# A change to a kernel

A Trainium2 kernel in Tile for eight cores. Each change is traced through the code before it is run; then its result is given, and at the end why.

## The inputs

From the reference program:

~~~python
kernel_name = 'mk_pixart_seq_d2_seqx_r2_33bc91'
~~~

The reference program's inputs, by name, type and shape, before any split over the cores:

~~~text
x: bfloat16 [8, 512, 512]
ctx_1024: bfloat16 [8, 77, 512]
cond_1024: bfloat16 [8, 512]
L0_xcond_Wq: bfloat16 [512, 512]
L0_xcond_bq: bfloat16 [512]
L0_xcond_Wkv: bfloat16 [512, 1024]
L0_xcond_bkv: bfloat16 [1024]
L0_xcond_Wp: bfloat16 [512, 512]
L0_xcond_bp: bfloat16 [512]
L0_xcond_Wss_q: bfloat16 [512, 1024]
L0_xcond_bss_q: bfloat16 [1024]
L0_xcond_Wss_kv: bfloat16 [512, 1024]
L0_xcond_bss_kv: bfloat16 [1024]
L1_xcond_W_mod: bfloat16 [512, 3072]
L1_xcond_b_mod: bfloat16 [3072]
L1_xcond_W_qkv: bfloat16 [512, 1536]
L1_xcond_b_qkv: bfloat16 [1536]
L1_xcond_W_proj: bfloat16 [512, 512]
L1_xcond_b_proj: bfloat16 [512]
L1_xcond_W_qc: bfloat16 [512, 512]
L1_xcond_b_qc: bfloat16 [512]
L1_xcond_W_kvc: bfloat16 [512, 1024]
L1_xcond_b_kvc: bfloat16 [1024]
L1_xcond_W_cproj: bfloat16 [512, 512]
L1_xcond_b_cproj: bfloat16 [512]
L1_xcond_W_mlp1: bfloat16 [512, 2048]
L1_xcond_b_mlp1: bfloat16 [2048]
L1_xcond_W_mlp2: bfloat16 [2048, 512]
L1_xcond_b_mlp2: bfloat16 [512]
~~~

## The kernel

This version passes the check below.

~~~python
from concourse import mybir
import concourse.bass as bass
from concourse.masks import make_identity
from concourse.kernels.custom_comms.mesh import tile_mesh_alltoall_device, tile_mesh_allgather_device
F32 = mybir.dt.float32
BF = mybir.dt.bfloat16
AF = mybir.ActivationFunctionType
ALU = mybir.AluOpType
ALL = ("core_a", "core_b", "hbm")
GROUPS = [list(range(8))]
SCALE = 32 ** -0.5
def input_shard_spec():
    return {
        "x": (ALL, None, None),
        "ctx_1024": (ALL, None, None),
        "L0_xcond_Wss_q": (None, ALL),
        "L0_xcond_Wss_kv": (None, ALL),
        "L1_xcond_W_mod": (None, ALL),
    }
def run(*gens):
    for g in gens:
        for _ in g:
            pass
def interleave(a, na, b, nb):
    ia = ib = 0
    la = lb = True
    while la or lb:
        if la and (not lb or ia * nb <= ib * na):
            ia += 1
            la = next(a, StopIteration) is not StopIteration
        else:
            ib += 1
            lb = next(b, StopIteration) is not StopIteration
def take(gen, n):
    for _ in range(n):
        if next(gen, StopIteration) is StopIteration:
            return
        yield
def kernel(tc, ins, outs):
    with (
        tc.tile_pool(name="wt", bufs=1) as wt,
        tc.tile_pool(name="act", bufs=1) as act,
        tc.tile_pool(name="small", bufs=3) as sm,
        tc.tile_pool(name="pS", bufs=2, space=bass.MemoryType.PSUM) as pS,
        tc.tile_pool(name="pA", bufs=2, space=bass.MemoryType.PSUM) as pA,
    ):
        build(tc, tc.nc, ins, outs, wt, act, sm, pS, pA)
def build(tc, nc, ins, outs, wt, act, sm, pS, pA):
    V, S, G, T = nc.vector, nc.scalar, nc.gpsimd, nc.tensor
    def psA(shape=(128, 512), dt=F32, th="a"):
        return pA.tile(list(shape), dt, name="ps" + th, tag=th)
    def after(ld, ev):
        tc.add_manual_dep(ld.ins, ev.ins.name,
                          mybir.DependencyInfo(mybir.DependencyClass.Sync, mybir.DependencyReason.DATA), reason="load order")
    def urgent(gen, offset):
        while True:
            with tc.high_priority(offset=offset):
                if next(gen, StopIteration) is StopIteration:
                    return
            yield
    phase = tc.block(schedule_with_timeline_sim=True)
    phase.__enter__()
    W = {}
    def slot(name, shape):
        r, c = ins[name].shape
        n = 1
        for d in shape[1:]:
            n *= d
        t = wt.tile([128, r // 128 * c], BF, name="w_" + name)
        v = t[:, 0:n]
        if len(shape) == 3:
            v = v.rearrange("p (a b) -> p a b", b=shape[2])
        return v
    def loadw(name, q=nc.sync, gate=None):
        r, c = ins[name].shape
        t = slot(name, [128, r // 128, c])
        W[name] = t
        ld = q.dma_start(t, ins[name].rearrange("(k p) c -> p k c", p=128))
        if gate is not None:
            after(ld, gate)
        return t
    def order(later, earlier):
        tc.add_manual_dep(later.ins, earlier.ins.name,
                          mybir.DependencyInfo(mybir.DependencyClass.NoSync, mybir.DependencyReason.SCHED_ONLY),
                          reason="issue order")
    warm = act.tile([128, 1], F32, name="warm")
    V.memset(warm[:], 0.0)
    S.activation(warm[:], warm[:], AF.Exp)
    cond = act.tile([8, 512], BF, name="cond")
    nc.sync.dma_start(cond[:], ins["cond_1024"][:, :])
    wmod = loadw("L1_xcond_W_mod")
    wssq = loadw("L0_xcond_Wss_q")
    wsskv = loadw("L0_xcond_Wss_kv")
    ctx = act.tile([77, 512], BF, name="ctx")
    nc.sync.dma_start(ctx[:], ins["ctx_1024"][0])
    brows = [act.tile([24, 128], BF, name="brow0"), act.tile([68, 128], BF, name="brow1")]
    boff = {}
    def loadb(names, i, q, gate=None):
        o = 0
        for n in names:
            c = ins[n].shape[0] // 128
            ld = q.dma_start(brows[i][o:o + c, :], ins[n][:].rearrange("(c p) -> c p", p=128))
            if gate is not None:
                order(ld, gate)
            boff[n] = (i, o)
            o += c
    xin = [act.tile([128, 2, 512], BF, name="xin%d" % i) for i in range(2)]
    for i in range(2):
        nc.sync.dma_start(xin[i][:], ins["x"][0, 256 * i:256 * i + 256].rearrange("(t p) c -> p t c", p=128))
    ident = act.tile([128, 128], BF, name="ident")
    make_identity(nc, ident[:])
    mhalf = act.tile([128, 2], F32, name="mhalf")
    G.memset(mhalf[:], -0.5)
    ones = act.tile([128, 128], BF, name="ones")
    G.memset(ones[:], 1.0)
    loadb(["L0_xcond_bss_q", "L0_xcond_bss_kv", "L0_xcond_bq", "L1_xcond_b_qc"], 0, nc.gpsimd)
    cps = psA((128, 32), BF)
    for j in range(4):
        T.transpose(cps[:, j * 8:(j + 1) * 8], cond[:, j * 128:(j + 1) * 128], ident[0:8, 0:8])
    ce = act.tile([128, 32], F32, name="ce")
    ce_exp = S.activation(ce[:], cps[:], AF.Exp, scale=-1.0)
    loadb(["L0_xcond_bkv", "L1_xcond_b_mod", "L1_xcond_b_qkv", "L1_xcond_b_kvc", "L1_xcond_b_mlp1"], 1, nc.scalar, ce_exp)
    V.tensor_scalar_add(ce[:], ce[:], 1.0)
    V.reciprocal(ce[:], ce[:])
    cs = act.tile([128, 32], BF, name="cs")
    silu = V.tensor_tensor(out=cs[:], in0=cps[:], in1=ce[:], op=ALU.mult)
    mps = psA((128, 5, 8))
    for i in range(5):
        for k in range(4):
            w = (wssq[:, k, :], wsskv[:, k, :], wmod[:, k, 0:128], wmod[:, k, 128:256], wmod[:, k, 256:384])[i]
            lastm = T.matmul(mps[:, i, :], w, cs[:, k * 8:(k + 1) * 8], start=(k == 0), stop=(k == 3))
    msend = act.tile([128, 8, 5], F32, name="msend")
    sent = V.tensor_copy(msend[:].rearrange("p s i -> p i s"), mps[:])
    mrecv = act.tile([128, 8, 5], F32, name="mrecv")
    tile_mesh_alltoall_device(tc, mrecv[:], msend[:], replica_groups=GROUPS)
    loadw("L0_xcond_Wkv", gate=sent)
    loadw("L0_xcond_Wq", gate=sent)
    bb = {}
    def loadbb(n):
        bb[n] = act.tile([128, 512], BF, name="bb_" + n)
        after(nc.sync.dma_start(bb[n][:], ins[n][:].partition_broadcast(128)), sent)
    loadbb("L0_xcond_bp")
    loadw("L0_xcond_Wp", gate=sent)
    loadw("L1_xcond_W_qkv", gate=sent)
    loadbb("L1_xcond_b_proj")
    loadw("L1_xcond_W_proj", gate=sent)
    loadw("L1_xcond_W_kvc", gate=sent)
    loadw("L1_xcond_W_qc", gate=sent)
    loadbb("L1_xcond_b_cproj")
    loadw("L1_xcond_W_cproj", gate=sent)
    loadw("L1_xcond_W_mlp1", gate=sent)
    loadbb("L1_xcond_b_mlp2")
    loadw("L1_xcond_W_mlp2", gate=sent)
    wps = psA((128, 512), F32, "b")
    for k in range(24):
        wm = T.matmul(wps[:, 0:256], ones[:], wmod[:, 1, 0:256], start=True, stop=True)
        if k == 0:
            order(wm, lastm)
    bcols = [None, None]
    def bias_columns(i):
        n = brows[i].shape[0]
        ps = psA((128, n), BF)
        T.transpose(ps[:], brows[i][:], ident[0:n, 0:n])
        bcols[i] = act.tile([128, n], F32, name="bcol%d" % i)
        V.tensor_copy(bcols[i][:], ps[:])
    def bc(n, j, w=1):
        i, o = boff[n]
        return bcols[i][:, o + j:o + j + w]
    def evac(out, ps, eng, sc=None, bi=None):
        if eng == "v":
            if sc is None and bi is None:
                V.tensor_copy(out, ps)
            elif sc is None:
                V.tensor_scalar_add(out, ps, bi)
            else:
                V.tensor_scalar(out=out, in0=ps, scalar1=sc, scalar2=bi, op0=ALU.mult, op1=ALU.add)
        else:
            if bi is None:
                S.copy(out, ps)
            elif sc is None:
                S.activation(out, ps, AF.Identity, bias=bi)
            else:
                S.activation(out, ps, AF.Identity, bias=bi, scale=sc)
    def ln(xts, P, eps, outs_, late=None):
        n = len(xts)
        mv = sm.tile([128, n, 2], F32, name="mv%d" % n)
        for t in range(n):
            st = sm.tile([128, 6], F32, name="st")
            bn = V.bn_stats(st[:P], xts[t])
            if late is not None:
                order(bn, late)
            V.bn_aggr(mv[:P, t, :], st[:P])
        rs = sm.tile([128, n], F32, name="rs%d" % n)
        V.tensor_scalar_add(rs[:P], mv[:P, :, 1], eps)
        G.tensor_tensor(out=rs[:P], in0=rs[:P], in1=mhalf[:P, 0:n], op=ALU.pow)
        for t in range(n):
            V.tensor_scalar(out=outs_[t], in0=xts[t], scalar1=mv[:P, t, 0:1], scalar2=rs[:P, t:t + 1],
                            op0=ALU.subtract, op1=ALU.mult)
    def transposed(h, nt, P, name, engs, th, sc=None, bi=None, bufs=1):
        o = act.tile([128, 4, nt * P], BF, name=name, bufs=bufs)
        for j in range(4):
            ps = psA((128, nt * P), BF, th)
            for t in range(nt):
                T.transpose(ps[:, t * P:(t + 1) * P], h[:P, t, j * 128:(j + 1) * 128], ident[:P, :P])
            evac(o[:, j, :], ps[:], engs[j % len(engs)], sc and sc(j), bi and bi(j))
        return o
    def proj_T(w, c0, src, n, bias, out, engs, th, js=range(4)):
        for j in js:
            ps = psA((128, n), F32, th)
            for k in range(4):
                T.matmul(ps[:], w[:, k, c0 + j * 128:c0 + (j + 1) * 128], src[:, k, :], start=(k == 0), stop=(k == 3))
            evac(out[:, j, :], ps[:], engs[j % len(engs)], None, bias(j))
            yield
    def value_tile(name, kts):
        o = act.tile([128, kts, 16, 33], BF, name=name)
        G.memset(o[:, :, :, 32:33], 1.0)
        return o
    def values(w, c0, src, t, P, o, kt, eng, th):
        ps = psA((128, 512), F32, th)
        for k in range(4):
            T.matmul(ps[:P], src[:, k, t * P:(t + 1) * P], w[:, k, c0:c0 + 512], start=(k == 0), stop=(k == 3))
        evac(o[:P, kt, :, 0:32], ps[:P].rearrange("p (h d) -> p h d", d=32), eng)
    def half_tile(name, bufs=2):
        return act.tile([128, 4, 256], BF, name=name, bufs=bufs)
    inv = act.tile([128, 6, 4, 8], F32, name="inv")
    class Attention:
        def __init__(self, n, qT, kT, va, kts, P, vbias, engs, th, safe):
            self.n, self.qT, self.kT, self.va, self.kts, self.P = n, qT, kT, va, kts, P
            self.vbias, self.engs, self.th, self.safe = vbias, engs, th, safe
            self.pt = {}
            self.aT = half_tile("aT", 3)
            self.after = None
        def pt_tile(self, g, pr, k0, w):
            self.pt[g, pr, k0] = act.tile([128, 2, w, 256], BF, name="PT%d" % w, bufs=14 if w == 2 else 6)
            return self.pt[g, pr, k0]
        def weights(self, g, pr, k0):
            P, w = self.P, min(self.kts, 2)
            PT = self.pt_tile(g, pr, k0, w)
            s = pS.tile([128, 2, 2, 256], F32, name="s")
            for kk in range(w):
                for i in range(2):
                    h = pr * 2 + i
                    self.score = T.matmul(s[:P, i, kk, :], self.kT[32 * h:32 * h + 32, g, (k0 + kk) * P:(k0 + kk + 1) * P],
                             self.qT[32 * h:32 * h + 32, g, :], start=True, stop=True)
            self.last = S.activation(PT[:P], s[:P, :, 0:w, :], AF.Exp, scale=SCALE)
            if self.after is not None:
                order(self.last, self.after)
                self.after = None
        def weights_safe(self, g, pr):
            P, w, n = self.P, min(self.kts, 2), self.P * self.kts
            PTs = [self.pt_tile(g, pr, k0, w) for k0 in range(0, self.kts, 2)]
            for i in range(2):
                h = pr * 2 + i
                for qi in range(2):
                    s = pS.tile([128, 512], F32, name="s")
                    T.matmul(s[:, 0:n], self.qT[32 * h:32 * h + 32, g, qi * 128:(qi + 1) * 128],
                             self.kT[32 * h:32 * h + 32, g, 0:n], start=True, stop=True)
                    m = sm.tile([128, 1], F32, name="m")
                    V.reduce_max(m[:], s[:, 0:n], axis=mybir.AxisListType.X)
                    V.tensor_scalar_mul(m[:], m[:], -SCALE)
                    pq = act.tile([128, 512], BF, name="yo1", bufs=2)
                    S.activation(pq[:, 0:n], s[:, 0:n], AF.Exp, scale=SCALE, bias=m[:])
                    for kt in range(self.kts):
                        ps = psA((128, 128), BF, self.th)
                        T.transpose(ps[:P], pq[:, kt * P:(kt + 1) * P], ident[:])
                        V.tensor_copy(PTs[kt // 2][:P, i, kt % 2, qi * 128:(qi + 1) * 128], ps[:P])
        def weigh(self, g, pr):
            P = self.P
            if pr == 0:
                self.av = psA((128, 2, 4, 33), F32, self.th)
            av = self.av
            for i in range(2):
                for qi in range(2):
                    for kt in range(self.kts):
                        mm = T.matmul(av[:, qi, 2 * pr + i, :], self.pt[g, pr, kt // 2 * 2][:P, i, kt % 2, qi * 128:(qi + 1) * 128],
                                 self.va[:P, kt, 4 * g + 2 * pr + i, :], start=(kt == 0), stop=(kt == self.kts - 1))
                        if i + qi + kt == 0 and not self.safe:
                            order(mm, self.score)
            if pr == 1:
                r = inv[:, self.n, g, :].rearrange("p (q h) -> p q h", q=2)
                V.reciprocal(r, av[:, :, :, 32])
                ob = sm.tile([128, 2, 128], BF, name="ob")
                V.tensor_tensor(out=ob[:].rearrange("p q (h d) -> p q h d", d=32), in0=av[:, :, :, 0:32],
                                in1=r.unsqueeze(3).to_broadcast([128, 2, 4, 32]), op=ALU.mult)
                ps = psA((128, 256), BF, self.th)
                for qi in range(2):
                    T.transpose(ps[:, qi * 128:(qi + 1) * 128], ob[:, qi, :], ident[:])
                evac(self.aT[:, g, :], ps[:], self.engs[g % len(self.engs)], None, self.vbias(g))
        def early(self, k0):
            for g in range(4):
                for pr in range(2):
                    self.weights(g, pr, k0)
                    yield
        def rest(self, k0s):
            prev = None
            for g in range(4):
                for pr in range(2):
                    if self.safe:
                        self.weights_safe(g, pr)
                    else:
                        for k0 in k0s:
                            self.weights(g, pr, k0)
                    yield
                    if prev is not None:
                        self.weigh(*prev)
                        yield
                    prev = (g, pr)
            self.weigh(*prev)
            yield
    marks = {}
    def post(aT, w, bias, xin_, x, hx, th, acts, eps=1e-6):
        for t in range(2):
            ps = psA((128, 512), F32, th)
            T.matmul(ps[:], ident[:], bias[:], start=True, stop=False)
            for k in range(4):
                T.matmul(ps[:], aT[:, k, t * 128:(t + 1) * 128], w[:, k, :], start=False, stop=(k == 3))
            rs = sm.tile([128, 1], F32, name="rs", bufs=6)
            if acts:
                ssum = sm.tile([128, 1], F32, name="sum")
                nm = sm.tile([128, 1], F32, name="nm", bufs=6)
                ssq = sm.tile([128, 1], F32, name="ssq")
                V.scalar_tensor_tensor(out=x[:, t, :], in0=ps[:], scalar=1.0, in1=xin_[:, t, :], op0=ALU.mult, op1=ALU.add,
                                       accum_out=ssum[:])
                V.tensor_scalar_mul(nm[:], ssum[:], -1.0 / 512)
                junk = act.tile([128, 512], BF, name="junk")
                S.activation(junk[:], x[:, t, :], AF.Square, bias=nm[:], accum_out=ssq[:])
                V.tensor_scalar(out=rs[:], in0=ssq[:], scalar1=1.0 / 512, scalar2=eps, op0=ALU.mult, op1=ALU.add)
            else:
                V.tensor_tensor(out=x[:, t, :], in0=ps[:], in1=xin_[:, t, :], op=ALU.add)
                mv = sm.tile([128, 2], F32, name="mv", bufs=6)
                st = sm.tile([128, 6], F32, name="st")
                V.bn_stats(st[:], x[:, t, :])
                V.bn_aggr(mv[:], st[:])
                V.tensor_scalar_add(rs[:], mv[:, 1:2], eps)
                nm = sm.tile([128, 1], F32, name="nm", bufs=6)
                V.tensor_scalar_mul(nm[:], mv[:, 0:1], -1.0)
            marks["pow"] = G.tensor_tensor(out=rs[:], in0=rs[:], in1=mhalf[:, 0:1], op=ALU.pow)
            marks["norm%d" % t] = (V, G)[t].tensor_scalar(out=hx[:, t, :], in0=x[:, t, :], scalar1=nm[:], scalar2=rs[:],
                                                          op0=ALU.add, op1=ALU.mult)
            yield
    mod_kv = act.tile([128, 8], F32, name="mod_kv")
    mod_q = act.tile([128, 8], F32, name="mod_q")
    mod_m = act.tile([128, 24], F32, name="mod_m")
    def modulations():
        bias_columns(0)
        V.tensor_tensor(out=mod_kv[:], in0=mrecv[:, :, 1], in1=bc("L0_xcond_bss_kv", 0, 8), op=ALU.add)
        V.tensor_scalar_add(mod_kv[:, 0:4], mod_kv[:, 0:4], 1.0)
        V.tensor_tensor(out=mod_q[:], in0=mrecv[:, :, 0], in1=bc("L0_xcond_bss_q", 0, 8), op=ALU.add)
        V.tensor_scalar_add(mod_q[:, 0:4], mod_q[:, 0:4], 1.0)
    def modulations_m():
        V.tensor_tensor(out=mod_m[:].rearrange("p (r i) -> p r i", i=3), in0=mrecv[:, :, 2:5],
                        in1=bc("L1_xcond_b_mod", 0, 24).rearrange("p (r i) -> p r i", i=3), op=ALU.add)
        V.tensor_scalar_add(mod_m[:, 4:8], mod_m[:, 4:8], 1.0)
        V.tensor_scalar_add(mod_m[:, 16:20], mod_m[:, 16:20], 1.0)
    gates = {}
    def gate_bcast(c0, name, th):
        ps = psA((128, 512), F32, th)
        for j in range(4):
            dg = sm.tile([128, 128], BF, name="dg")
            V.tensor_scalar_mul(dg[:], ident[:], mod_m[:, c0 + j:c0 + j + 1])
            T.matmul(ps[:, j * 128:(j + 1) * 128], ones[:], dg[:], start=True, stop=True)
        gates[name] = act.tile([128, 512], BF, name=name)
        V.tensor_copy(gates[name][:], ps[:])
    def fold_a():
        for k in range(4):
            f = G.tensor_tensor(out=W["L1_xcond_W_proj"][:, k, :], in0=W["L1_xcond_W_proj"][:, k, :], in1=gates["gate_a"][:], op=ALU.mult)
            order(f, marks["pow"])
    def fold_m(th):
        gate_bcast(20, "gate_m", th)
        yield
    def verdict():
        x = inv[:].rearrange("p a g h -> p (a g h)")
        ext = sm.tile([128, 2], F32, name="ext")
        order(V.reduce_max(ext[:, 0:1], x, axis=mybir.AxisListType.X), marks["norm0"])
        V.tensor_reduce(out=ext[:, 1:2], in_=x, op=ALU.min, axis=mybir.AxisListType.X)
        V.tensor_scalar(out=ext[:, 0:1], in0=ext[:, 0:1], scalar1=1e28, scalar2=None, op0=ALU.is_le)
        V.tensor_scalar(out=ext[:, 1:2], in0=ext[:, 1:2], scalar1=1e-34, scalar2=None, op0=ALU.is_ge)
        bad = sm.tile([128, 1], F32, name="bad")
        V.tensor_tensor(out=bad[:], in0=ext[:, 0:1], in1=ext[:, 1:2], op=ALU.mult)
        V.tensor_scalar(out=bad[:], in0=bad[:], scalar1=-1.0, scalar2=1.0, op0=ALU.mult, op1=ALU.add)
        return bad
    def decide(flags):
        s = sm.tile([128, 1], BF, name="fsum")
        order(V.reduce_max(s[:], flags, axis=mybir.AxisListType.X), marks["v"])
        ps = psA((128, 1), F32, "a")
        T.matmul(ps[:], ones[:], s[:], start=True, stop=True)
        fl = act.tile([128, 1], mybir.dt.int32, name="flag")
        V.tensor_scalar(out=fl[:], in0=ps[:], scalar1=0.5, scalar2=None, op0=ALU.is_ge)
        return nc.values_load(fl[0:1, 0:1], min_val=0, max_val=1)
    def forward(safe):
        h1 = act.tile([128, 1, 512], BF, name="h1")
        ln([ctx[:]], 77, 1e-5, [h1[:77, 0, :]], late=None if safe else sent)
        hxs = []
        for i in range(2):
            hx = act.tile([128, 2, 512], BF, name="hx", bufs=3)
            ln([xin[i][:, t, :] for t in range(2)], 128, 1e-5, [hx[:, t, :] for t in range(2)],
               late=None if safe else sent)
            hxs.append(hx)
        if not safe:
            modulations()
        c1T = transposed(h1, 1, 77, "c1T", "vs", "a", lambda j: mod_kv[:, j:j + 1], lambda j: mod_kv[:, 4 + j:5 + j])
        kT0 = act.tile([128, 4, 77], BF, name="kT0")
        va0 = value_tile("va0", 1)
        q0 = [half_tile("qT") for _ in range(2)]
        wkv, wq, wp, wqkv = W["L0_xcond_Wkv"], W["L0_xcond_Wq"], W["L0_xcond_Wp"], W["L1_xcond_W_qkv"]
        wproj, wkvc, wqc, wcproj = (W["L1_xcond_W_" + n] for n in ("proj", "kvc", "qc", "cproj"))
        wm1, wm2 = W["L1_xcond_W_mlp1"], W["L1_xcond_W_mlp2"]
        def queries0(i, th):
            xqT = transposed(hxs[i], 2, 128, "xT", "vs", th, lambda j: mod_q[:, j:j + 1], lambda j: mod_q[:, 4 + j:5 + j], bufs=2)
            yield
            yield from proj_T(wq, 0, xqT, 256, lambda j: bc("L0_xcond_bq", j), q0[i], "vs", th)
        if not safe:
            bias_columns(1)
        run(proj_T(wkv, 0, c1T, 77, lambda j: bc("L0_xcond_bkv", j), kT0, "vs", "a"))
        run(queries0(0, "b"))
        values(wkv, 512, c1T, 0, 77, va0, 0, "s", "a")
        x = [act.tile([128, 2, 512], F32, name="x", bufs=2) for _ in range(2)]
        if not safe:
            modulations_m()
        kT1 = act.tile([128, 4, 512], BF, name="kT1")
        va1 = value_tile("va1", 4)
        q1 = [half_tile("qT1") for _ in range(2)]
        def cross0(i, th):
            return Attention(i, q0[i], kT0, va0, 1, 77, lambda j: bc("L0_xcond_bkv", 4 + j), "v", th, safe)
        def qkv(i, aT, th):
            hx = act.tile([128, 2, 512], BF, name="hx", bufs=3)
            yield from urgent(post(aT, wp, bb["L0_xcond_bp"], xin[i], x[i], hx, th, acts=True), 400 if i else 0)
            xT = transposed(hx, 2, 128, "xT", "vs", th, lambda j: mod_m[:, 4 + j:5 + j], lambda j: mod_m[:, j:j + 1], bufs=2)
            yield
            for j in range(4):
                yield from proj_T(wqkv, 512, xT, 256, lambda j: bc("L1_xcond_b_qkv", 4 + j), kT1[:, :, 256 * i:256 * i + 256], "v", th, [j])
                yield from proj_T(wqkv, 0, xT, 256, lambda j: bc("L1_xcond_b_qkv", j), q1[i], "v", th, [j])
            for t in range(2):
                values(wqkv, 1024, xT, t, 128, va1, 2 * i + t, "v", th)
                yield
        att0 = [cross0(0, "a"), cross0(1, "a")]
        interleave(att0[0].rest([0]), 16, queries0(1, "b"), 5)
        if not safe:
            gate_bcast(8, "gate_a", "b")
            G.tensor_tensor(out=bb["L1_xcond_b_proj"][:], in0=bb["L1_xcond_b_proj"][:], in1=gates["gate_a"][:], op=ALU.mult)
        interleave(att0[1].rest([0]), 16, qkv(0, att0[0].aT, "b"), 15)
        att1 = [Attention(2 + i, q1[i], kT1, va1, 4, 128, lambda j: bc("L1_xcond_b_qkv", 8 + j), "v", "a", safe) for i in range(2)]
        kT2 = act.tile([128, 4, 77], BF, name="kT2")
        va2 = value_tile("va2", 1)
        def context2(th):
            h2 = act.tile([128, 1, 512], BF, name="h1")
            ln([ctx[:]], 77, 1e-6, [h2[:77, 0, :]])
            yield
            c2T = transposed(h2, 1, 77, "c1T", "v", th)
            yield
            yield from proj_T(wkvc, 0, c2T, 77, lambda j: bc("L1_xcond_b_kvc", j), kT2, "v", th)
            values(wkvc, 512, c2T, 0, 77, va2, 0, "v", th)
            yield
            if not safe:
                yield from fold_m(th)
        if safe:
            run(qkv(1, att0[1].aT, "a"), context2("b"), att1[0].rest([]), att1[1].rest([]))
        else:
            def early_context():
                yield from att1[0].early(0)
                yield from context2("b")
            interleave(early_context(), 14, qkv(1, att0[1].aT, "a"), 15)
            fold_a()
            run(att1[0].rest([2]))
        last = [None, None]
        gelus = [None, None]
        hx3 = [None, None]
        def after_self(i, th):
            hx = act.tile([128, 2, 512], BF, name="hx", bufs=3)
            yield from post(att1[i].aT, wproj, bb["L1_xcond_b_proj"], x[i], x[i], hx, th, acts=i == 1)
            xT = transposed(hx, 2, 128, "xT", "vs" if i else "v", th, bufs=2)
            yield
            q2 = half_tile("qT")
            yield from proj_T(wqc, 0, xT, 256, lambda j: bc("L1_xcond_b_qc", j), q2, "v", th)
            a2 = Attention(4 + i, q2, kT2, va2, 1, 77, lambda j: bc("L1_xcond_b_kvc", 4 + j), "v", th, safe)
            if i == 1 and not safe:
                while gelus[0] is None:
                    yield
                a2.after = gelus[0]
            yield from a2.rest([0])
            last[i] = None if safe else a2.last
            hx3[i] = act.tile([128, 2, 512], BF, name="hx", bufs=3)
            yield from post(a2.aT, wcproj, bb["L1_xcond_b_cproj"], x[i], x[i], hx3[i], th, acts=True)
        def mlp(i, th):
            xT = transposed(hx3[i], 2, 128, "xTm", "vs", th, lambda j: mod_m[:, 16 + j:17 + j], lambda j: mod_m[:, 12 + j:13 + j], bufs=2)
            yield
            flag = None
            for t in range(2):
                hT = slot(("L0_xcond_Wkv", "L0_xcond_Wq", "L0_xcond_Wp", "L1_xcond_W_qc")[2 * i + t], [128, 16, 128])
                for m in range(16):
                    ps = psA((128, 128), F32, "ab"[m % 2] if i else th)
                    for k in range(4):
                        T.matmul(ps[:], wm1[:, k, m * 128:(m + 1) * 128], xT[:, k, t * 128:(t + 1) * 128], start=(k == 0), stop=(k == 3))
                    g = S.activation(hT[:, m, :], ps[:], AF.Gelu_apprx_tanh, bias=bc("L1_xcond_b_mlp1", m))
                    if m == 0 and t == 0 and not safe:
                        order(g, att1[1].last if i == 0 else last[1])
                    yield
                if t == 1:
                    gelus[i] = g
                r0 = i * 256 + t * 128
                ncol = 2 if i == 1 and t == 1 else 1
                w = 512 // ncol
                for c in range(ncol):
                    cc = slice(c * w, c * w + w)
                    ex = 2 if i == 1 and t == 0 else 0
                    ps = psA((128, w), F32, th)
                    T.matmul(ps[:], ident[:], bb["L1_xcond_b_mlp2"][:, cc], start=True, stop=False)
                    for m in range(16):
                        T.matmul(ps[:], hT[:, m, :], wm2[:, m, cc], start=False, stop=(m == 15))
                        if m % 4 == 3:
                            yield
                    yo = act.tile([128, w + ex], BF, name="yo%d" % (ncol + ex), bufs=2 - ex // 2)
                    yg = act.tile([128, 512], F32, name="yg", bufs=2)
                    V.tensor_tensor(out=yg[:, 0:w], in0=ps[:], in1=gates["gate_m"][:, cc], op=ALU.mult)
                    marks["v"] = V.tensor_tensor(out=yo[:, 0:w], in0=yg[:, 0:w], in1=x[i][:, t, cc], op=ALU.add)
                    if ex:
                        if safe:
                            V.memset(yo[:, w:w + ex], 0.0)
                        else:
                            V.tensor_copy(yo[:, w:w + ex], verdict()[:].to_broadcast([128, 2]))
                    if ncol == 2 and c == 0:
                        every = slot("L1_xcond_W_kvc", [128, 8, w])
                    elif t == 0:
                        every = slot("L1_xcond_W_qkv", [128, 8, w + ex])
                    else:
                        every = act.tile([128, 8, w], BF, name="every%d" % ncol)[:]
                    tile_mesh_allgather_device(tc, every, yo[:], "R p f -> S p R f", replica_groups=GROUPS)
                    nc.sync.dma_start(outs[0][:, r0:r0 + 128, cc].rearrange("b p f -> p b f"), every[:, :, 0:w])
                    if ex and not safe:
                        flag = act.tile([128, 8], BF, name="flags")
                        G.tensor_copy(flag[:], every[:, :, w])
                    yield
            return flag
        if safe:
            for i in range(2):
                run(after_self(i, "a"), mlp(i, "b"))
            return None
        r, f = att1[1].rest([0, 2]), urgent(after_self(0, "b"), 300)
        interleave(take(r, 10), 10, take(f, 7), 7)
        interleave(take(r, 1), 1, take(f, 16), 16)
        interleave(r, 5, f, 3)
        interleave(urgent(after_self(1, "a"), 500), 30, mlp(0, "b"), 45)
        flag = []
        def second():
            flag.append((yield from mlp(1, "b")))
        run(second())
        return decide(flag[0][:])
    flag = forward(False)
    phase.__exit__(None, None, None)
    with tc.If(flag > 0):
        for n in ("L0_xcond_Wkv", "L0_xcond_Wq", "L0_xcond_Wp", "L1_xcond_W_qkv", "L1_xcond_W_kvc", "L1_xcond_W_qc"):
            loadw(n)
        forward(True)
~~~

## The check

Each version is built for the chip and then run in the instruction-level simulator with its race detector on. The run must end, and the outputs must be finite and agree with the reference within bounds. A version can fail by a data race, a semaphore race, a deadlock, NaN or inf, wrong values, a read of memory that it has not written, or a refusal by the build. The simulator fills memory that was never written with NaN and refuses most reads of bytes that still belong to an earlier tile. Tile gives a tile its slot at its first write; tiles of one tag take their slots in the order in which the code first writes them, while other ready work may be reordered; a deadlock over slots is found when the kernel is built. The race detector takes semaphore waits and drains, with what follows from them, as order. Queue order serves between TensorE's matmuls and transposes, except in the row-tile case below; on another engine it does not order a compute instruction's write after an earlier compute instruction's read, whatever the distance. It also counts as data races, when nothing orders them, two engines on one PSUM bank and 32-partition quadrant, reads included; two matmuls from different row tiles of one tiling mode into one bank and quadrant; and two Pool instructions in which different Q7 cores both read or both write the same 16 partitions, the cores being counted from each operand's start partition. A wait on an engine's compute instruction covers its earlier compute instructions. Most reads of SBUF or PSUM bytes last written under another tensor's name are refused, padding included.

## Change 1, to the kernel above

~~~diff
--- before.py
+++ after.py
@@ -31,6 +31,9 @@
         else:
             ib += 1
             lb = next(b, StopIteration) is not StopIteration
+def seq(*gens):
+    for g in gens:
+        yield from g
 def take(gen, n):
     for _ in range(n):
         if next(gen, StopIteration) is StopIteration:
@@ -197,7 +200,7 @@
             V.tensor_scalar(out=outs_[t], in0=xts[t], scalar1=mv[:P, t, 0:1], scalar2=rs[:P, t:t + 1],
                             op0=ALU.subtract, op1=ALU.mult)
     def transposed(h, nt, P, name, engs, th, sc=None, bi=None, bufs=1):
-        o = act.tile([128, 4, nt * P], BF, name=name, bufs=bufs)
+        o = act.tile([128, 4, nt * P], BF, name="%s%d" % (name, nt), bufs=bufs)
         for j in range(4):
             ps = psA((128, nt * P), BF, th)
             for t in range(nt):
@@ -224,34 +227,37 @@
         return act.tile([128, 4, 256], BF, name=name, bufs=bufs)
     inv = act.tile([128, 6, 4, 8], F32, name="inv")
     class Attention:
-        def __init__(self, n, qT, kT, va, kts, P, vbias, engs, th, safe):
-            self.n, self.qT, self.kT, self.va, self.kts, self.P = n, qT, kT, va, kts, P
+        def __init__(self, r, qT, kT, va, kts, P, n, vbias, engs, th, safe):
+            self.r, self.qT, self.kT, self.va, self.kts, self.P, self.n = r, qT, kT, va, kts, P, n
             self.vbias, self.engs, self.th, self.safe = vbias, engs, th, safe
+            self.w, self.nq = min(kts, 512 // n), n // 128
             self.pt = {}
-            self.aT = half_tile("aT", 3)
+            self.aT = act.tile([128, 4, n], BF, name="aT%d" % self.nq, bufs=3)
             self.after = None
-        def pt_tile(self, g, pr, k0, w):
-            self.pt[g, pr, k0] = act.tile([128, 2, w, 256], BF, name="PT%d" % w, bufs=14 if w == 2 else 6)
+        def pt_tile(self, g, pr, k0):
+            big = self.w * self.n == 512
+            self.pt[g, pr, k0] = act.tile([128, 2, self.w, self.n], BF, name="PT%d" % (self.w * self.n),
+                                          bufs=11 if big else 6 if self.n == 256 else 4, tag="PT%d" % (self.w * self.n))
             return self.pt[g, pr, k0]
         def weights(self, g, pr, k0):
-            P, w = self.P, min(self.kts, 2)
-            PT = self.pt_tile(g, pr, k0, w)
-            s = pS.tile([128, 2, 2, 256], F32, name="s")
+            P, w, n = self.P, self.w, self.n
+            PT = self.pt_tile(g, pr, k0)
+            s = pS.tile([128, 2, 512], F32, name="s")
             for kk in range(w):
                 for i in range(2):
                     h = pr * 2 + i
-                    self.score = T.matmul(s[:P, i, kk, :], self.kT[32 * h:32 * h + 32, g, (k0 + kk) * P:(k0 + kk + 1) * P],
-                             self.qT[32 * h:32 * h + 32, g, :], start=True, stop=True)
-            self.last = S.activation(PT[:P], s[:P, :, 0:w, :], AF.Exp, scale=SCALE)
+                    self.score = T.matmul(s[:P, i, kk * n:(kk + 1) * n], self.kT[32 * h:32 * h + 32, g, (k0 + kk) * P:(k0 + kk + 1) * P],
+                                          self.qT[32 * h:32 * h + 32, g, :], start=True, stop=True)
+            self.last = S.activation(PT[:P].rearrange("p i w n -> p i (w n)"), s[:P, :, 0:w * n], AF.Exp, scale=SCALE)
             if self.after is not None:
                 order(self.last, self.after)
                 self.after = None
         def weights_safe(self, g, pr):
-            P, w, n = self.P, min(self.kts, 2), self.P * self.kts
-            PTs = [self.pt_tile(g, pr, k0, w) for k0 in range(0, self.kts, 2)]
+            P, w, n = self.P, self.w, self.P * self.kts
+            PTs = [self.pt_tile(g, pr, k0) for k0 in range(0, self.kts, w)]
             for i in range(2):
                 h = pr * 2 + i
-                for qi in range(2):
+                for qi in range(self.nq):
                     s = pS.tile([128, 512], F32, name="s")
                     T.matmul(s[:, 0:n], self.qT[32 * h:32 * h + 32, g, qi * 128:(qi + 1) * 128],
                              self.kT[32 * h:32 * h + 32, g, 0:n], start=True, stop=True)
@@ -263,27 +269,27 @@
                     for kt in range(self.kts):
                         ps = psA((128, 128), BF, self.th)
                         T.transpose(ps[:P], pq[:, kt * P:(kt + 1) * P], ident[:])
-                        V.tensor_copy(PTs[kt // 2][:P, i, kt % 2, qi * 128:(qi + 1) * 128], ps[:P])
+                        V.tensor_copy(PTs[kt // w][:P, i, kt % w, qi * 128:(qi + 1) * 128], ps[:P])
         def weigh(self, g, pr):
-            P = self.P
+            P, w, nq = self.P, self.w, self.nq
             if pr == 0:
-                self.av = psA((128, 2, 4, 33), F32, self.th)
+                self.av = psA((128, nq, 4, 33), F32, self.th)
             av = self.av
             for i in range(2):
-                for qi in range(2):
+                for qi in range(nq):
                     for kt in range(self.kts):
-                        mm = T.matmul(av[:, qi, 2 * pr + i, :], self.pt[g, pr, kt // 2 * 2][:P, i, kt % 2, qi * 128:(qi + 1) * 128],
-                                 self.va[:P, kt, 4 * g + 2 * pr + i, :], start=(kt == 0), stop=(kt == self.kts - 1))
+                        mm = T.matmul(av[:, qi, 2 * pr + i, :], self.pt[g, pr, kt // w * w][:P, i, kt % w, qi * 128:(qi + 1) * 128],
+                                      self.va[:P, kt, 4 * g + 2 * pr + i, :], start=(kt == 0), stop=(kt == self.kts - 1))
                         if i + qi + kt == 0 and not self.safe:
                             order(mm, self.score)
             if pr == 1:
-                r = inv[:, self.n, g, :].rearrange("p (q h) -> p q h", q=2)
+                r = inv[:, self.r // 2, g, 4 * (self.r % 2):4 * (self.r % 2) + 4 * nq].rearrange("p (q h) -> p q h", q=nq)
                 V.reciprocal(r, av[:, :, :, 32])
-                ob = sm.tile([128, 2, 128], BF, name="ob")
+                ob = sm.tile([128, nq, 128], BF, name="ob%d" % nq)
                 V.tensor_tensor(out=ob[:].rearrange("p q (h d) -> p q h d", d=32), in0=av[:, :, :, 0:32],
-                                in1=r.unsqueeze(3).to_broadcast([128, 2, 4, 32]), op=ALU.mult)
-                ps = psA((128, 256), BF, self.th)
-                for qi in range(2):
+                                in1=r.unsqueeze(3).to_broadcast([128, nq, 4, 32]), op=ALU.mult)
+                ps = psA((128, self.n), BF, self.th)
+                for qi in range(nq):
                     T.transpose(ps[:, qi * 128:(qi + 1) * 128], ob[:, qi, :], ident[:])
                 evac(self.aT[:, g, :], ps[:], self.engs[g % len(self.engs)], None, self.vbias(g))
         def early(self, k0):
@@ -308,8 +314,8 @@
             self.weigh(*prev)
             yield
     marks = {}
-    def post(aT, w, bias, xin_, x, hx, th, acts, eps=1e-6):
-        for t in range(2):
+    def post(nt, aT, w, bias, xin_, x, hx, th, acts, eps=1e-6):
+        for t in range(nt):
             ps = psA((128, 512), F32, th)
             T.matmul(ps[:], ident[:], bias[:], start=True, stop=False)
             for k in range(4):
@@ -392,7 +398,7 @@
         ln([ctx[:]], 77, 1e-5, [h1[:77, 0, :]], late=None if safe else sent)
         hxs = []
         for i in range(2):
-            hx = act.tile([128, 2, 512], BF, name="hx", bufs=3)
+            hx = act.tile([128, 2, 512], BF, name="hx2", bufs=3)
             ln([xin[i][:, t, :] for t in range(2)], 128, 1e-5, [hx[:, t, :] for t in range(2)],
                late=None if safe else sent)
             hxs.append(hx)
@@ -421,10 +427,10 @@
         va1 = value_tile("va1", 4)
         q1 = [half_tile("qT1") for _ in range(2)]
         def cross0(i, th):
-            return Attention(i, q0[i], kT0, va0, 1, 77, lambda j: bc("L0_xcond_bkv", 4 + j), "v", th, safe)
+            return Attention(2 * i, q0[i], kT0, va0, 1, 77, 256, lambda j: bc("L0_xcond_bkv", 4 + j), "v", th, safe)
         def qkv(i, aT, th):
-            hx = act.tile([128, 2, 512], BF, name="hx", bufs=3)
-            yield from urgent(post(aT, wp, bb["L0_xcond_bp"], xin[i], x[i], hx, th, acts=True), 400 if i else 0)
+            hx = act.tile([128, 2, 512], BF, name="hx2", bufs=3)
+            yield from urgent(post(2, aT, wp, bb["L0_xcond_bp"], xin[i], x[i], hx, th, acts=True), 400 if i else 0)
             xT = transposed(hx, 2, 128, "xT", "vs", th, lambda j: mod_m[:, 4 + j:5 + j], lambda j: mod_m[:, j:j + 1], bufs=2)
             yield
             for j in range(4):
@@ -439,7 +445,9 @@
             gate_bcast(8, "gate_a", "b")
             G.tensor_tensor(out=bb["L1_xcond_b_proj"][:], in0=bb["L1_xcond_b_proj"][:], in1=gates["gate_a"][:], op=ALU.mult)
         interleave(att0[1].rest([0]), 16, qkv(0, att0[0].aT, "b"), 15)
-        att1 = [Attention(2 + i, q1[i], kT1, va1, 4, 128, lambda j: bc("L1_xcond_b_qkv", 8 + j), "v", "a", safe) for i in range(2)]
+        qs1 = (q1[0], q1[1][:, :, 0:128], q1[1][:, :, 128:256])
+        att1 = [Attention((4, 6, 7)[i], qs1[i], kT1, va1, 4, 128, (256, 128, 128)[i], lambda j: bc("L1_xcond_b_qkv", 8 + j), "v", "a", safe)
+                for i in range(3)]
         kT2 = act.tile([128, 4, 77], BF, name="kT2")
         va2 = value_tile("va2", 1)
         def context2(th):
@@ -454,7 +462,7 @@
             if not safe:
                 yield from fold_m(th)
         if safe:
-            run(qkv(1, att0[1].aT, "a"), context2("b"), att1[0].rest([]), att1[1].rest([]))
+            run(qkv(1, att0[1].aT, "a"), context2("b"), *(a.rest([]) for a in att1))
         else:
             def early_context():
                 yield from att1[0].early(0)
@@ -462,66 +470,75 @@
             interleave(early_context(), 14, qkv(1, att0[1].aT, "a"), 15)
             fold_a()
             run(att1[0].rest([2]))
-        last = [None, None]
-        gelus = [None, None]
-        hx3 = [None, None]
+        last = [None] * 3
+        gelus = [None] * 3
+        hx3 = [None] * 3
+        xs = (x[0], x[1][:, 0:1, :], x[1][:, 1:2, :])
         def after_self(i, th):
-            hx = act.tile([128, 2, 512], BF, name="hx", bufs=3)
-            yield from post(att1[i].aT, wproj, bb["L1_xcond_b_proj"], x[i], x[i], hx, th, acts=i == 1)
-            xT = transposed(hx, 2, 128, "xT", "vs" if i else "v", th, bufs=2)
-            yield
-            q2 = half_tile("qT")
-            yield from proj_T(wqc, 0, xT, 256, lambda j: bc("L1_xcond_b_qc", j), q2, "v", th)
-            a2 = Attention(4 + i, q2, kT2, va2, 1, 77, lambda j: bc("L1_xcond_b_kvc", 4 + j), "v", th, safe)
-            if i == 1 and not safe:
-                while gelus[0] is None:
-                    yield
+            nt = 1 if i else 2
+            n = 128 * nt
+            hx = act.tile([128, nt, 512], BF, name="hx%d" % nt, bufs=3)
+            yield from post(nt, att1[i].aT, wproj, bb["L1_xcond_b_proj"], xs[i], xs[i], hx, th, acts=i > 0)
+            xT = transposed(hx, nt, 128, "xT", "vs" if i else "v", th, bufs=2)
+            yield
+            q2 = act.tile([128, 4, n], BF, name="q2%d" % nt, bufs=2)
+            yield from proj_T(wqc, 0, xT, n, lambda j: bc("L1_xcond_b_qc", j), q2, "v", th)
+            a2 = Attention((8, 10, 11)[i], q2, kT2, va2, 1, 77, n, lambda j: bc("L1_xcond_b_kvc", 4 + j), "v", th, safe)
+            if i == 2 and not safe:
+                assert gelus[0] is not None
                 a2.after = gelus[0]
             yield from a2.rest([0])
             last[i] = None if safe else a2.last
-            hx3[i] = act.tile([128, 2, 512], BF, name="hx", bufs=3)
-            yield from post(a2.aT, wcproj, bb["L1_xcond_b_cproj"], x[i], x[i], hx3[i], th, acts=True)
+            hx3[i] = act.tile([128, nt, 512], BF, name="hx%d" % nt, bufs=3)
+            yield from post(nt, a2.aT, wcproj, bb["L1_xcond_b_cproj"], xs[i], xs[i], hx3[i], th, acts=True)
         def mlp(i, th):
-            xT = transposed(hx3[i], 2, 128, "xTm", "vs", th, lambda j: mod_m[:, 16 + j:17 + j], lambda j: mod_m[:, 12 + j:13 + j], bufs=2)
+            nt = 1 if i else 2
+            n = 128 * nt
+            xT = transposed(hx3[i], nt, 128, "xTm", "vs", th, lambda j: mod_m[:, 16 + j:17 + j], lambda j: mod_m[:, 12 + j:13 + j], bufs=nt % 2 + 1)
             yield
             flag = None
-            for t in range(2):
-                hT = slot(("L0_xcond_Wkv", "L0_xcond_Wq", "L0_xcond_Wp", "L1_xcond_W_qc")[2 * i + t], [128, 16, 128])
-                for m in range(16):
-                    ps = psA((128, 128), F32, "ab"[m % 2] if i else th)
-                    for k in range(4):
-                        T.matmul(ps[:], wm1[:, k, m * 128:(m + 1) * 128], xT[:, k, t * 128:(t + 1) * 128], start=(k == 0), stop=(k == 3))
-                    g = S.activation(hT[:, m, :], ps[:], AF.Gelu_apprx_tanh, bias=bc("L1_xcond_b_mlp1", m))
-                    if m == 0 and t == 0 and not safe:
-                        order(g, att1[1].last if i == 0 else last[1])
-                    yield
-                if t == 1:
-                    gelus[i] = g
-                r0 = i * 256 + t * 128
-                ncol = 2 if i == 1 and t == 1 else 1
+            hT = slot(("L0_xcond_Wkv", "L0_xcond_Wq", "L0_xcond_Wp")[i], [128, 16, n])
+            for m in range(16):
+                if i:
+                    ps = psA((128, n), F32, "ab"[m % 2])[:]
+                else:
+                    if m % 4 == 0:
+                        s4 = pS.tile([128, 2, 512], F32, name="s")
+                    ps = s4[:, m % 4 // 2, m % 2 * 256:m % 2 * 256 + 256]
+                for k in range(4):
+                    T.matmul(ps, wm1[:, k, m * 128:(m + 1) * 128], xT[:, k, :], start=(k == 0), stop=(k == 3))
+                g = S.activation(hT[:, m, :], ps, AF.Gelu_apprx_tanh, bias=bc("L1_xcond_b_mlp1", m))
+                if m == 0 and not safe:
+                    for e in ((att1[2].last, last[1]), (last[2],), (last[2],))[i]:
+                        order(g, e)
+                gelus[i] = g if m == 15 else None
+                yield
+            for t in range(nt):
+                r0 = (0, 256, 384)[i] + t * 128
+                ncol = 2 if i == 2 else 1
                 w = 512 // ncol
                 for c in range(ncol):
                     cc = slice(c * w, c * w + w)
-                    ex = 2 if i == 1 and t == 0 else 0
+                    ex = 2 if i == 2 and c == 0 else 0
                     ps = psA((128, w), F32, th)
                     T.matmul(ps[:], ident[:], bb["L1_xcond_b_mlp2"][:, cc], start=True, stop=False)
                     for m in range(16):
-                        T.matmul(ps[:], hT[:, m, :], wm2[:, m, cc], start=False, stop=(m == 15))
+                        T.matmul(ps[:], hT[:, m, t * 128:(t + 1) * 128], wm2[:, m, cc], start=False, stop=(m == 15))
                         if m % 4 == 3:
                             yield
-                    yo = act.tile([128, w + ex], BF, name="yo%d" % (ncol + ex), bufs=2 - ex // 2)
-                    yg = act.tile([128, 512], F32, name="yg", bufs=2)
+                    yo = act.tile([128, w + ex], BF, name="yo%d" % (ncol + ex), bufs=2 - c - ex // 2)
+                    yg = act.tile([128, 512], F32, name="yg", bufs=1)
                     V.tensor_tensor(out=yg[:, 0:w], in0=ps[:], in1=gates["gate_m"][:, cc], op=ALU.mult)
-                    marks["v"] = V.tensor_tensor(out=yo[:, 0:w], in0=yg[:, 0:w], in1=x[i][:, t, cc], op=ALU.add)
+                    marks["v"] = V.tensor_tensor(out=yo[:, 0:w], in0=yg[:, 0:w], in1=xs[i][:, t, cc], op=ALU.add)
                     if ex:
                         if safe:
                             V.memset(yo[:, w:w + ex], 0.0)
                         else:
                             V.tensor_copy(yo[:, w:w + ex], verdict()[:].to_broadcast([128, 2]))
-                    if ncol == 2 and c == 0:
-                        every = slot("L1_xcond_W_kvc", [128, 8, w])
-                    elif t == 0:
-                        every = slot("L1_xcond_W_qkv", [128, 8, w + ex])
+                    if ex or (i == 0 and t == 1):
+                        every = slot("L1_xcond_W_kvc", [128, 8, w + ex])
+                    elif t == 0 and i < 2:
+                        every = slot("L1_xcond_W_qkv", [128, 8, w])
                     else:
                         every = act.tile([128, 8, w], BF, name="every%d" % ncol)[:]
                     tile_mesh_allgather_device(tc, every, yo[:], "R p f -> S p R f", replica_groups=GROUPS)
@@ -532,22 +549,28 @@
                     yield
             return flag
         if safe:
-            for i in range(2):
+            for i in range(3):
                 run(after_self(i, "a"), mlp(i, "b"))
             return None
-        r, f = att1[1].rest([0, 2]), urgent(after_self(0, "b"), 300)
-        interleave(take(r, 10), 10, take(f, 7), 7)
-        interleave(take(r, 1), 1, take(f, 16), 16)
-        interleave(r, 5, f, 3)
-        interleave(urgent(after_self(1, "a"), 500), 30, mlp(0, "b"), 45)
+        r0, f0 = att1[1].rest([0]), urgent(after_self(0, "b"), 300)
+        interleave(take(r0, 12), 12, take(f0, 7), 7)
+        interleave(r0, 4, take(f0, 16), 16)
+        r1, f1 = att1[2].rest([0]), after_self(1, "b")
+        interleave(take(r1, 12), 12, seq(take(f1, 1), f0, take(f1, 5)), 8)
+        interleave(take(r1, 2), 2, take(f1, 16), 16)
+        run(r1)
+        m0, f2 = mlp(0, "b"), urgent(after_self(2, "a"), 500)
+        interleave(seq(f1, take(f2, 5)), 6, take(m0, 17), 17)
+        interleave(f2, 18, m0, 10)
+        run(mlp(1, "b"))
         flag = []
-        def second():
-            flag.append((yield from mlp(1, "b")))
-        run(second())
+        def final():
+            flag.append((yield from mlp(2, "b")))
+        run(final())
         return decide(flag[0][:])
     flag = forward(False)
     phase.__exit__(None, None, None)
     with tc.If(flag > 0):
-        for n in ("L0_xcond_Wkv", "L0_xcond_Wq", "L0_xcond_Wp", "L1_xcond_W_qkv", "L1_xcond_W_kvc", "L1_xcond_W_qc"):
+        for n in ("L0_xcond_Wkv", "L0_xcond_Wq", "L0_xcond_Wp", "L1_xcond_W_qkv", "L1_xcond_W_kvc"):
             loadw(n)
         forward(True)
~~~

### Trace

1. The hunks, in order.
- `seq` is added as a chaining helper.
- `transposed` now names tiles with `nt`, giving tags c1T1, xT2, xT1, xTm2 and xTm1.
- `Attention` takes `r` and `n`, with `w = min(kts, 512 // n)` and `nq = n // 128`. Its tags become aT2/aT1, PT512 (11 slots), PT256 (6), PT128 (4) and ob2/ob1.
- `inv` is indexed by `r // 2` and `r % 2`. `post` takes `nt`. hx splits into hx2 and hx1.
- Self-attention becomes three pieces of 256, 128 and 128 rows, and `after_self` and `mlp` follow.
- mlp 0 accumulates in pS. The `every` slots, yo and yg change.
- The driver at the end is rewritten, and the reload of W_qc goes.

2. Generator counts, since `order(g, e)` with `e` None would stop the build. `after_self(0)` yields 2 + 1 + 4 + 16 + 2 = 25. The two others yield 1 + 1 + 4 + 16 + 1 = 23. `rest` yields 8 + 7 + 1 = 16. f0 gives 7, then 16, leaving 2, so `seq(take(f1, 1), f0, take(f1, 5))` is 8, as passed. f1 has then given 6, and `take(f1, 16)` makes 22.

3. Is `last[1]` set before mlp 0 reads it? In `interleave(seq(f1, take(f2, 5)), 6, take(m0, 17), 17)`, 0 <= 0 sends the first trip to f1. This is its 23rd `next`: it leaves `rest`, executes `last[i] = None if safe else a2.last`, and runs the last `post`. Then 17 <= 0 is false, so m0 does its transpose; 17 <= 6 is false, so m0 reaches m = 0. `last[1]` exists by one step, and `att1[2].last` exists before `run(r1)`. `hx3[0]` was filled in f0's tail.

4. Can `assert gelus[0] is not None` fire? `take(m0, 17)` covers the transpose and m = 0..15, and `gelus[i] = g if m == 15 else None` ends non-None. f2 has only five steps in that interleave. Its sixth is the last `proj_T` column and its seventh makes `a2`, both in the next call, and `interleave` drains both sides first. The assert holds. f2 then has 18 steps left and m0 has 2 * 5 = 10, matching the arguments.

5. Attention indices. Piece 0 has n = 256 and w = 2, so `kt // w * w` gives keys 0 and 2; `early(0)` and `rest([2])` produce both. Pieces 1 and 2 have n = 128 and w = 4, so key 0 serves kt 0..3 and `rest([0])` produces it. Cross attention has w = 1. Score columns end at w * n = 512 at most, within one 2 KiB bank. `i` chooses the bank, so row tiles 32h of a pair stay in different banks. `qs1` slices q1[1] into 0:128 and 128:256, both written by `qkv(1)`.

6. Is every byte of `inv` written before `verdict`? r = 0, 2, 4, 8 fill planes 0, 1, 2, 4 with eight columns. r = 6 and 7 fill plane 3 as 0:4 and 4:8; r = 10 and 11 do so in plane 5. `verdict` runs only in mlp 2, c = 0, after f2 is exhausted. All six planes are covered.

7. PT512 slots. `early` holds 8. `rest([2])` adds two before `weigh(0, 0)` frees two: a peak of 10 against 11. The later pieces need about two. PT128 also needs two of four. `order(mm, self.score)` names a score whose s slot depends only on earlier exps and gelus, so no cycle appears.

8. Slots across order edges. s4 tiles are first written before any score of `a2` 2, because step 4 puts all 16 gelus first in code. The exp with `after = gelus[0]` waits on something earlier, and gelu m = 0 waits for exps that precede it. The s tag therefore runs forward. For the "b" tag, f0's `av` is finished before f1 uses "b", and m0 shares it with f1 only in f1's last `post`, whose tile lives within one step. f2 holds "a" alone.

9. PSUM in mlp 0: `ps = s4[:, m % 4 // 2, m % 2 * 256:m % 2 * 256 + 256]` puts two groups in a bank. m = 1's start clears bits, not data, over the bank (the Trainium skill's PSUM page), and group 0 has stopped in code order. Could k = 0 of m = 1 slip between m = 0's matmuls while xT columns still arrive? Same-bank TensorE accesses within one tensor keep queue order, and ACT reads against PE writes of one bank are serialized by the bank tracker. m = 1 waits for m = 0's gelu, which only costs time. All four matmuls use K = 128, one row tile.

10. Other tags. hx1 has four tiles in three slots: f1 hx, hx3[1], f2 hx, hx3[2]; the fourth reuses f1 hx, read by f1's transpose long before. aT1 likewise: the fourth, `a2` 2, reuses att1[1].aT, read by f1's first `post`. xTm2 has one tile per forward. yo1 keeps two slots; yo4 and yo2 get `2 - c - ex // 2` = 1 each, consistently.

11. `slot` shapes. hT 0 is 16 * 256 = 4096 columns in L0 Wkv (4 * 1024). hT 1 and 2 are 2048 in Wq and Wp. `every`: 8 * 512 = 4096 in W_qkv and W_kvc, 8 * 258 = 2064 in W_kvc. The old weights' last readers (qkv, context2, layer 0) all precede these. `yo` of 258 is fully written before the gather, with the flag pair at column 256, which `every[:, :, w]` reads. W_qc is no longer overwritten, so the second forward reads it intact without a reload.

12. SBUF delta in bytes per partition: xT1 +2048, hx1 +3072, aT1 +3072, q22 and q21 +6144, PT512 -6144, PT128 +2048, ob1 +768, yg -2048, yo -1024, every1 -8192, xTm 0. The sum is -256. PSUM stays at 4 + 4 banks.

13. Engine legality. `post` with nt = 1 normalises on Vector only, so Pool gets less work, and its operands start at partition 0. `r` with q = 1 matches `av[:, :, :, 32]`. `xs[1]` and `xs[2]` are disjoint slices of x[1], written by `qkv(1)`.

14. The safe path. `range(0, kts, w)` gives two PT tiles for piece 0 and one for the others, and `PTs[kt // w]` agrees. It skips the assert and the `order` calls. mlp 0 overwrites W_kvc and W_qkv only after `run(qkv(1...), context2...)`. The inside of the gather helper is not shown; its call form is unchanged and the widths stay even.

15. Weighing: no fault was reached. The riskiest access is mlp 0's gelu ordered on `last[1]`, which is available by one generator step; the first trip of `interleave` into f1 closes it. Next is the shared s4 bank, closed by same-tensor bank ordering. The forecast is a pass, with residual risk in slot scheduling and the unseen collective.

Verdict before the run: it passes the check (chance of passing: 82 in 100).

### Result

The version passed the check.

## Why change 1 passed

A near version read memory that it had not written, or went out of bounds:

~~~text
concourse.bass_interp.WorkerFailure: Worker process crashed during simulation: 1 (exit code 1), 2 (exit code 1), 3 (exit code 1), 4 (exit code 1), 5 (exit code 1), 6 (exit code 1), 7 (exit code 1), 8 (exit code 1)
Worker 1 raised RuntimeError: Attempt to read data for sbuf tensor aT1_772 (id: 114) accessed memory that's uninitialized
(The other workers' errors are in this exception's `raised`, and on stderr.)
~~~

From that version to this one:

~~~diff
--- before.py
+++ after.py
@@ -555,7 +555,7 @@
         r0, f0 = att1[1].rest([0]), urgent(after_self(0, "b"), 300)
         interleave(take(r0, 12), 12, take(f0, 7), 7)
-        interleave(take(r0, 2), 2, take(f0, 16), 16)
+        interleave(r0, 4, take(f0, 16), 16)
         r1, f1 = att1[2].rest([0]), after_self(1, "b")
-        interleave(seq(r0, take(r1, 12)), 14, seq(take(f1, 1), f0, take(f1, 5)), 8)
+        interleave(take(r1, 12), 12, seq(take(f1, 1), f0, take(f1, 5)), 8)
         interleave(take(r1, 2), 2, take(f1, 16), 16)
         run(r1)
~~~

The weakest place is `after_self(1, "b")`. Its first step runs `post`, whose matmuls read `aT[:, k, ...]` for all four k of `att1[1].aT`. Group 3 is written only by `evac(self.aT[:, g, :], ...)` in the last `weigh`.

`rest([0])` yields 16 times: step 14 ends at `weights(3, 1)`, step 15 is `weigh(3, 0)` and step 16 is `weigh(3, 1)`. Here r0 takes 12 steps, then `interleave(r0, 4, take(f0, 16), 16)` drains it, because `interleave` runs until both sides end. Only afterwards is f1 stepped. `run(r1)` does the same for `att1[2]` before f2, and `run(att1[0].rest([2]))` for `att1[0]` before f0.

The near version took 12 and 2 steps, then ran `interleave(seq(r0, take(r1, 12)), 14, seq(take(f1, 1), f0, take(f1, 5)), 8)`. Its first trip made r0's step 15. Then 8 <= 0 was false, so f1 ran `post` with step 16 still unissued, and k = 3 read an unwritten group. The message names `aT1_772`. Of the 128-row aT1 tiles it can only be `att1[1].aT`: `run(r1)` finishes `att1[2].aT` before f2, and each `a2` finishes its `rest` before the `post` that reads it.

The deciding rule is in the check and the message: most reads of memory that was not written are refused, this matmul's among them. Dependencies come from the accesses already traced, so a read traced before its write finds no write to wait for.

On a chip. No chip run of this version is shown, and a pass in the simulator leaves that open.

The trace in hindsight. The forecast was right. In step 9 queue order keeps m = 1 out of m = 0's group, and so does its wait for m = 0's gelu, which the step also names. The generator counts of step 2 (25, 23 and 16) and the SBUF sum of -256 in step 12 recount correctly.

Steps 2 to 4 decided most, but they traced `last` and `gelus`, never whether `rest` had written `att1[1].aT` before f1's `post`; step 10 looked only at the aT1 slots. The line that mattered, `interleave(r0, 4, take(f0, 16), 16)`, was counted on the f0 side alone, and step 15 named another access as riskiest.

The pass settles the slot-scheduling doubt. The collective's inside rested on unseen lines, and the pass shows its new widths ran.

To carry over. When generators that emit a producer and its consumer are re-interleaved, count the producer's steps and check that its last write is emitted before the consumer's first step reads the whole tile.
